# A change to a kernel

A Trainium2 kernel in raw Bass. Each change is traced through the code before it is run; then its result is given, and at the end why.

## The inputs

From the reference program:

~~~python
kernel_name = 'mk_dlrm_tower_d1_rec_r8_031a1e'
~~~

The reference program's inputs, by name, type and shape:

~~~text
dense_ctx: float32 [1024, 16]
ids: int32 [1024, 16]
tbl_0: float32 [1000, 256]
tbl_1: float32 [1250, 256]
tbl_2: float32 [1250, 256]
tbl_3: float32 [1000, 256]
tbl_4: float32 [1000, 256]
tbl_5: float32 [1000, 256]
tbl_6: float32 [1250, 256]
tbl_7: float32 [12500, 256]
tbl_8: float32 [1000, 256]
tbl_9: float32 [1250, 256]
tbl_10: float32 [12500, 256]
tbl_11: float32 [1250, 256]
tbl_12: float32 [12500, 256]
tbl_13: float32 [12500, 256]
tbl_14: float32 [12500, 256]
tbl_15: float32 [12500, 256]
W_top1: float32 [64, 512]
b_top1: float32 [512]
W_top2: float32 [512, 256]
b_top2: float32 [256]
W_top3: float32 [256, 1]
L0_rec_Ws: float32 [3, 16, 256]
L0_rec_bs: float32 [3, 16]
~~~

## The kernel

This version passes the check below.

~~~python
from contextlib import ExitStack
import concourse.bass as bass
from concourse import mybir
ALU = mybir.AluOpType
ACT = mybir.ActivationFunctionType
F32 = mybir.dt.float32
I32 = mybir.dt.int32
AX_X = mybir.AxisListType.X
P = 128
B = 1024
F = 16
E = 256
HALVES = E // P
FE = HALVES * P
TILES = B // P
STEPS = F // 2
LAYERS = 3
CTX = 16
H_IN = LAYERS * F + CTX
H1 = 512
H2 = 256
MAIN = [4 * j for j in range(STEPS)]
RING = sum(MAIN[:STEPS - 1])
SLOT = [sum(MAIN[:j]) if j < STEPS - 1 else MAIN[1] + MAIN[2] for j in range(STEPS)]
GROUP = 4
GROUP_SLOT = [SLOT[j] + GROUP * i for j in range(STEPS) for i in range(MAIN[j] // GROUP)]
ROUNDS = len(GROUP_SLOT) // 4
ROUND_STEP = [min(j for j in range(STEPS) if sum(MAIN[:j + 1]) >= 4 * GROUP * (r + 1)) for r in range(ROUNDS)]
DIAG_ROUND = ROUNDS - 2
ODD_ROUND = ROUNDS + 1
N_ROUND = ROUNDS + 2
BANKS = 5
BANK_OF_PRODUCTS = [(0, 0), (0, 1), (1, 0), (1, 1), (2, 0), (2, 1), (3, 1)]
BANK_ROUND = [1, 3, 6, 7, ODD_ROUND]
BANK_COLS = [GROUP * P] * 4 + [2 * P]
SUM_SLOTS = sum(BANK_COLS) // P
POOL_G_FIRST = [0] * STEPS
POOL_G = [0, 0, 1, 1, 2, 2, 3, 2]
POOL_G_LAST = [0, 1, 2, 3, 3, 4, 4, 4]
GATHERED_AT = [[], [], [0], [1, 2], [3], [4], [], [5, 6, 7]]
N_DVE = STEPS
N_POOL = sum(g > 0 for g in POOL_G)
XBANKS = 4
ACC_OF_BANK = [0, 1, 1, 0, 1]
ACC_OF_PT = 0
SETUP_STEPS = 10
SHARED = 6
def pool_features(t):
    if isinstance(t, int) and t in (0, TILES - 1):
        return POOL_G_LAST if t else POOL_G_FIRST
    return POOL_G
def pool_count(t, j):
    if isinstance(t, int) and t == 0:
        return 0
    return N_POOL * (t - 1) + sum(g > 0 for g in pool_features(t)[:j + 1])
def place(r):
    return r if r < DIAG_ROUND else r + 1
def rounds_of(slots):
    return [i // 4 for i, first in enumerate(GROUP_SLOT) if any(first <= s < first + GROUP for s in slots)]
def last_round(slots, before=ROUNDS):
    return place(max(r for r in rounds_of(slots) if r < before))
def build(nc, dense_ctx, ids, tables, W_top1, b_top1, W_top2, b_top2, W_top3, Ws, bs, out):
    with ExitStack() as ctx:
        def sb(name, shape, dt=F32):
            return ctx.enter_context(nc.sbuf_tensor(name, shape, dt))
        def ps(name, shape, dt=F32):
            return ctx.enter_context(nc.psum_tensor(name, shape, dt))
        def sem(name):
            return ctx.enter_context(nc.semaphore(name))
        idx = sb("idx", [P, 2, F], I32)
        rows = sb("rows", [P, F, E])
        xt = sb("xt", [P, 2, F, FE])
        prod = sb("prod", [P, RING, FE])
        diag = sb("diag", [P, F, FE])
        odd = sb("odd", [P, STEPS, FE])
        relu0 = sb("relu0", [P, SUM_SLOTS, P])
        pt = sb("pt", [P, GROUP * P])
        y = sb("y", [P, 2, F // 4, F // 2, 4 * F])
        h = sb("h", [P, 2, P])
        ident = sb("ident", [P, P])
        fold = sb("fold", [P, 2 * F])
        z0_part = sb("z0_part", [P, P])
        second = sb("second", [P, 1])
        w_rows = sb("w_rows", [LAYERS * F, E])
        w0 = sb("w0", [P, HALVES, 2, 2 * F])
        w0_half = sb("w0_half", [P, HALVES, 2 * F])
        w12 = sb("w12", [P, HALVES, 2 * F])
        bias_all = sb("bias_all", [P, LAYERS * F])
        bias_masked = sb("bias_masked", [P, F])
        bias0 = sb("bias0", [P, 1])
        bias0_2nd = sb("bias0_2nd", [P, 1])
        bias_bank = sb("bias_bank", [P, 3])
        vec_rows = sb("vec_rows", [8, P])
        vec = sb("vec", [P, 8])
        w1 = sb("w1", [H_IN, H1])
        w2 = sb("w2", [P, H1 // P, H2])
        h_t = sb("h_t", [H_IN, P])
        hid1 = sb("hid1", [P, H1 // P, P])
        hid2 = sb("hid2", [P, H2 // P, P])
        score = sb("score", [1, B])
        x_ps = [ps(f"x_ps{i}", [P, 2, FE]) for i in range(XBANKS)]
        acc = [ps(f"acc{i}", [P, GROUP * P]) for i in range(2)]
        p_ps = ps("p_ps", [P, F // 4, 2, F, 4])
        mlp = ps("mlp", [P, H1])
        late_banks = [bank[:, :, :].rearrange("p f e -> p (f e)") for bank in x_ps[1:4]]
        idx_loaded = [sem(f"idx_loaded{i}") for i in range(2)]
        ctx_loaded = [sem(f"ctx_loaded{i}") for i in range(2)]
        weights_loaded = sem("weights_loaded")
        rows_landed = [sem(f"rows_landed{j}") for j in range(STEPS)]
        zeroed = sem("zeroed")
        ident_ready = sem("ident_ready")
        setup_turned = sem("setup_turned")
        setup_copied = sem("setup_copied")
        setup_step = sem("setup_step")
        turned = sem("turned")
        copied = sem("copied")
        squared = sem("squared")
        dve_mult = sem("dve_mult")
        pool_mult = sem("pool_mult")
        odd_mult = sem("odd_mult")
        rounds_done = sem("rounds_done")
        projected = sem("projected")
        relued = sem("relued")
        pt_copied = sem("pt_copied")
        z0_summed = sem("z0_summed")
        z0_copied = sem("z0_copied")
        z0_folded = sem("z0_folded")
        z0_ready = sem("z0_ready")
        p_ready = sem("p_ready")
        y_ready = sem("y_ready")
        y_summed = sem("y_summed")
        y_shared = sem("y_shared")
        h_turned = sem("h_turned")
        h_copied = sem("h_copied")
        hid1_ready = sem("hid1_ready")
        hid1_relued = sem("hid1_relued")
        hid2_ready = sem("hid2_ready")
        hid2_relued = sem("hid2_relued")
        zero_ready = sem("zero_ready")
        score_ready = sem("score_ready")
        score_copied = sem("score_copied")
        out_written = sem("out_written")
        ids_t = ids.rearrange("(t p) f -> t p f", p=P)
        ctx_t = dense_ctx.rearrange("(t p) c -> t p c", p=P)
        def need(eng, semaphore, value):
            if not isinstance(value, int) or value > 0:
                eng.wait_ge(semaphore, value)
        def over_tiles(eng, tile):
            for t in range(3):
                tile(t, t % 2)
            with eng.Fori(0, (TILES - 4) // 2) as pair:
                tile(2 * pair + 3, 1)
                tile(2 * pair + 4, 0)
            tile(TILES - 1, (TILES - 1) % 2)
        def loads(t, parity):
            return 8 * (t - parity) + 16
        def scaled(t, layer, half, i):
            if is_last(t):
                return 4 * t + 3 * (layer - 1) + (3 if half else 2 if i >= F // 4 else 1)
            return 4 * t + 2 * (layer - 1) + half + 1
        def slots_of(j, features, others):
            return [SLOT[j] + 2 * j * f + g for f in features for g in others]
        def free_slots(eng, t, j, slots):
            if j == STEPS - 1:
                eng.wait_ge(rounds_done, N_ROUND * t + last_round(slots, before=ROUNDS - 2) + 1)
            elif not is_first(t):
                eng.wait_ge(rounds_done, N_ROUND * (t - 1) + last_round(slots) + 1)
        def is_first(t):
            return isinstance(t, int) and t == 0
        def is_last(t):
            return isinstance(t, int) and t == TILES - 1
        def exists(t):
            return not isinstance(t, int) or 0 <= t < TILES
        def mlp_bank(t):
            if isinstance(t, int) and t >= TILES - 3:
                return late_banks[t - (TILES - 3)]
            return mlp
        def tower(t, c):
            if is_last(t):
                return (late_banks[2], late_banks[0], acc[0], acc[1])[c][:, 0:P]
            return mlp_bank(t)[:, c * P:(c + 1) * P]
        def chunks(t, n, c):
            return n * t + (c + 1 if is_last(t) else n)
        block = ctx.enter_context(nc.Block())
        @block.sync
        def _(sp):
            sp.dma_start(idx[:, 0, :], ids_t[0]).then_inc(idx_loaded[0], 16)
            sp.dma_start(idx[:, 1, :], ids_t[1]).then_inc(idx_loaded[1], 16)
            sp.dma_start(w_rows[:, :], Ws.rearrange("l o e -> (l o) e")).then_inc(weights_loaded, 16)
            sp.dma_start(vec_rows[0:4, :], b_top1.rearrange("(c p) -> c p", p=P)).then_inc(weights_loaded, 16)
            sp.dma_start(vec_rows[4:6, :], b_top2.rearrange("(c p) -> c p", p=P)).then_inc(weights_loaded, 16)
            sp.dma_start(vec_rows[6:8, :], W_top3.rearrange("(c p) o -> c (p o)", p=P)).then_inc(weights_loaded, 16)
            sp.dma_start(bias_all[:, :], bs.rearrange("l o -> (l o)").partition_broadcast(P)).then_inc(weights_loaded, 16)
            sp.dma_start(w1[:, :], W_top1).then_inc(weights_loaded, 16)
            sp.dma_start(w2[:, :, :], W_top2.rearrange("(c p) n -> p c n", p=P)).then_inc(weights_loaded, 16)
            sp.dma_start(h[:, 0, LAYERS * F:H_IN], ctx_t[0]).then_inc(ctx_loaded[0], 16)
            sp.dma_start(h[:, 1, LAYERS * F:H_IN], ctx_t[1]).then_inc(ctx_loaded[1], 16)
            def load_idx(t, parity):
                sp.wait_ge(turned, STEPS * (t - 1))
                sp.dma_start(idx[:, parity, :], ids_t[t]).then_inc(idx_loaded[parity], 16)
            def load_ctx(t, parity):
                sp.wait_ge(h_turned, t - 1)
                sp.dma_start(h[:, parity, LAYERS * F:H_IN], ctx_t[t]).then_inc(ctx_loaded[parity], 16)
            load_idx(2, 0)
            load_idx(3, 1)
            with sp.Fori(0, TILES // 2 - 2) as pair:
                for parity in range(2):
                    load_idx(2 * pair + 4 + parity, parity)
                    load_ctx(2 * pair + 2 + parity, parity)
            load_ctx(TILES - 2, 0)
            load_ctx(TILES - 1, 1)
            sp.wait_ge(score_copied, TILES)
            sp.dma_start(out.rearrange("b o -> o b"), score[:, :]).then_inc(out_written, 16)
            sp.wait_ge(out_written, 16)
        @block.gpsimd
        def _(pool):
            pool.memset(ident[:, :], 0.0).then_inc(zeroed, 1)
            pool.wait_ge(zeroed, 1)
            pool.affine_select(out=ident[:, :], in_=ident[:, :], compare_op=ALU.not_equal, fill=1.0,
                               base=0, pattern=[[-1, P]], channel_multiplier=1).then_inc(ident_ready, 1)
            def gather(parity, j):
                for f in (2 * j, 2 * j + 1):
                    pool.indirect_dma_start(
                        out=rows[:, f, :], out_offset=None, in_=tables[f],
                        in_offset=bass.IndirectOffsetOnAxis(ap=idx[:, parity, f:f + 1], axis=0),
                    ).then_inc(rows_landed[j], 16)
            def multiply(t, parity, j):
                pool.wait_ge(copied, STEPS * t + j + 1)
                n = pool_features(t)[j]
                free_slots(pool, t, j, slots_of(j, (0, 1), range(n)))
                new_x = xt[:, parity, 2 * j:2 * j + 2, :]
                old_x = xt[:, parity, 0:n, :]
                out_ = prod[:, SLOT[j]:SLOT[j] + MAIN[j], :].rearrange("p (f g) e -> p f g e", f=2)[:, :, 0:n, :]
                if n == 1:
                    pool.tensor_tensor(out_[:, :, 0, :], old_x.to_broadcast([P, 2, FE]), new_x,
                                       ALU.mult).then_inc(pool_mult, 1)
                else:
                    pool.tensor_tensor(out_, old_x.unsqueeze(1).to_broadcast([P, 2, n, FE]),
                                       new_x.unsqueeze(2).to_broadcast([P, 2, n, FE]),
                                       ALU.mult).then_inc(pool_mult, 1)
            def multiply_odd(t, parity):
                pool.wait_ge(copied, STEPS * t + STEPS)
                need(pool, rounds_done, N_ROUND * t)
                by_pair = xt[:, parity, :, :].rearrange("p (j two) e -> p j two e", two=2)
                pool.tensor_tensor(odd[:, :, :], by_pair[:, :, 0, :], by_pair[:, :, 1, :],
                                   ALU.mult).then_inc(odd_mult, 1)
            def tile(t, parity):
                for j in range(STEPS):
                    if j == 2 and exists(t + 1):
                        pool.wait_ge(idx_loaded[1 - parity], loads(t + 1, 1 - parity))
                    if pool_features(t)[j]:
                        multiply(t, parity, j)
                    if j == STEPS - 1 and not is_first(t):
                        multiply_odd(t, parity)
                    if exists(t + 1):
                        for g in GATHERED_AT[j]:
                            if is_first(t):
                                pool.wait_ge(turned, g + 1)
                            gather(1 - parity, g)
                if is_first(t):
                    multiply_odd(t, parity)
            pool.wait_ge(idx_loaded[0], 16)
            for j in range(STEPS):
                gather(0, j)
            over_tiles(pool, tile)
        @block.scalar
        def _(act):
            act.wait_ge(setup_step, 2)
            act.wait_ge(setup_turned, 1)
            for half in range(HALVES):
                turned_w = mlp[:, half * 64:half * 64 + LAYERS * F]
                act.copy(w0[:, half, 0, 0:F], turned_w[:, 0:F])
                act.copy(w0[:, half, 1, F:2 * F], turned_w[:, 0:F])
                act.mul(w0_half[:, half, 0:F], turned_w[:, 0:F], 0.5)
                act.copy(w12[:, half, :], turned_w[:, F:3 * F])
            act.copy(vec[:, :], mlp[:, P:P + 8]).then_inc(setup_copied, 1)
            def features(t, parity, j):
                act.wait_ge(turned, STEPS * t + j + 1)
                if j == 0 and exists(t - 2):
                    act.wait_ge(projected, t - 1)
                    act.wait_ge(odd_mult, t - 1)
                act.copy(xt[:, parity, 2 * j:2 * j + 2, :], x_ps[j % XBANKS][:, :, :]).then_inc(copied, 1)
            def squares(t, parity, q):
                if q == 0:
                    need(act, rounds_done, N_ROUND * (t - 1) + DIAG_ROUND + 1 if exists(t - 1) else 0)
                act.wait_ge(copied, STEPS * t + 2 * q + 2)
                act.activation(diag[:, 4 * q:4 * q + 4, :], xt[:, parity, 4 * q:4 * q + 4, :],
                               ACT.Square).then_inc(squared, 1)
            def relu_bank(t, k):
                act.wait_ge(rounds_done, N_ROUND * t + BANK_ROUND[k] + 1)
                if k == 0 and exists(t - 1):
                    act.wait_ge(z0_summed, t)
                n = BANK_COLS[k] // P
                act.activation(relu0[:, GROUP * k:GROUP * k + n, :].rearrange("p n b -> p (n b)"),
                               acc[ACC_OF_BANK[k]][:, 0:BANK_COLS[k]], ACT.Relu,
                               bias=bias_bank[:, max(k - 2, 0):max(k - 2, 0) + 1], scale=2.0).then_inc(relued, 1)
            def copy_pt(t):
                act.wait_ge(projected, t + 1)
                need(act, p_ready, t)
                act.copy(pt[:, :], acc[ACC_OF_PT][:, :]).then_inc(pt_copied, 1)
            def copy_z0_part(t):
                act.wait_ge(z0_summed, t + 1)
                act.copy(z0_part[:, :], mlp[:, 0:P]).then_inc(z0_copied, 1)
            def copy_z0(t, parity):
                act.wait_ge(z0_folded, t + 1)
                act.wait_ge(ctx_loaded[parity], loads(t, parity))
                act.copy(h[:, parity, 0:F], mlp[:, 0:F]).then_inc(z0_ready, 1)
            def sum_layer(t, parity, layer, half, outputs=F // 2):
                for i in range(outputs):
                    if i == 0 or is_last(t) and half == 0 and i == F // 4:
                        act.wait_ge(y_ready, scaled(t, layer, half, i))
                    o = layer * F + half * (F // 2) + i
                    last = act.activation(y[:, half, :, i, :], y[:, half, :, i, :], ACT.Relu,
                                          bias=bias_all[:, o:o + 1], accum_out=h[:, parity, o:o + 1])
                last.then_inc(y_summed, 1)
            def copy_h(t):
                act.wait_ge(h_turned, t + 1)
                act.copy(h_t[:, :], tower(t, 0)[0:H_IN, :]).then_inc(h_copied, 1)
            def relu_hid1(t):
                for c in range(H1 // P):
                    act.wait_ge(hid1_ready, chunks(t, H1 // P, c))
                    act.activation(hid1[:, c, :], tower(t, c), ACT.Relu,
                                   bias=vec[:, c:c + 1]).then_inc(hid1_relued, 1)
            def relu_hid2(t):
                for c in range(H2 // P):
                    act.wait_ge(hid2_ready, chunks(t, H2 // P, c))
                    act.activation(hid2[:, c, :], tower(t, c), ACT.Relu,
                                   bias=vec[:, 4 + c:5 + c]).then_inc(hid2_relued, 1)
            def copy_score(t):
                act.wait_ge(score_ready, t + 1)
                act.copy(score[:, bass.ts(t, P)], tower(t, 2)[0:1, :]).then_inc(score_copied, 1)
            def tile(t, parity):
                one, two, three = exists(t - 1), exists(t - 2), exists(t - 3)
                other = 1 - parity
                features(t, parity, 3)
                features(t, parity, 4)
                if three:
                    copy_h(t - 3)
                if one:
                    relu_bank(t - 1, 2)
                if two:
                    sum_layer(t - 2, parity, 1, 1)
                features(t, parity, 5)
                if three:
                    relu_hid1(t - 3)
                if one:
                    relu_bank(t - 1, 3)
                features(t, parity, 6)
                if one:
                    relu_bank(t - 1, 4)
                features(t, parity, 7)
                if three:
                    relu_hid2(t - 3)
                squares(t, parity, 0)
                if three:
                    copy_score(t - 3)
                if two:
                    sum_layer(t - 2, parity, 2, 0)
                if exists(t + 1):
                    features(t + 1, other, 0)
                squares(t, parity, 1)
                if one:
                    copy_z0_part(t - 1)
                relu_bank(t, 0)
                if two:
                    sum_layer(t - 2, parity, 2, 1)
                if one:
                    copy_z0(t - 1, other)
                if exists(t + 1):
                    features(t + 1, other, 1)
                copy_pt(t)
                squares(t, parity, 2)
                if exists(t + 1):
                    features(t + 1, other, 2)
                relu_bank(t, 1)
                squares(t, parity, 3)
                if one:
                    sum_layer(t - 1, other, 1, 0)
            def finish(t, parity):
                other = 1 - parity
                relu_bank(t, 2)
                sum_layer(t - 1, other, 1, 1, F // 2 - SHARED)
                copy_h(t - 2)
                relu_bank(t, 3)
                relu_bank(t, 4)
                relu_hid1(t - 2)
                sum_layer(t - 1, other, 2, 0)
                sum_layer(t - 1, other, 2, 1, F // 2 - SHARED)
                relu_hid2(t - 2)
                copy_h(t - 1)
                sum_layer(t, parity, 1, 0)
                sum_layer(t, parity, 1, 1, F // 2 - SHARED)
                copy_score(t - 2)
                relu_hid1(t - 1)
                sum_layer(t, parity, 2, 0)
                relu_hid2(t - 1)
                sum_layer(t, parity, 2, 1, F // 2 - SHARED)
                copy_score(t - 1)
                copy_h(t)
                relu_hid1(t)
                relu_hid2(t)
                copy_score(t)
            for j in range(3):
                features(0, 0, j)
            act.wait_ge(setup_step, SETUP_STEPS)
            over_tiles(act, tile)
            finish(TILES - 1, (TILES - 1) % 2)
        @block.vector
        def _(dve):
            dve.memset(w0[:, :, :, :], 0.0).then_inc(setup_step, 1)
            dve.memset(w0_half[:, :, :], 0.0).then_inc(setup_step, 1)
            dve.memset(h[:, :, H_IN:P], 0.0)
            dve.memset(fold[:, F:2 * F], 0.0)
            steps = [2]
            def link(instruction):
                instruction.then_inc(setup_step, 1)
                steps[0] += 1
                dve.wait_ge(setup_step, steps[0])
            dve.wait_ge(ident_ready, 1)
            dve.wait_ge(weights_loaded, 16 * 7)
            link(dve.tensor_reduce(fold[:, 0:F], ident[:, :].rearrange("p (k o) -> p o k", o=F), AX_X, ALU.add))
            link(dve.tensor_reduce(second[:, :], ident[:, :].rearrange("p (k o) -> p k o", o=2 * F)[:, :, F:2 * F],
                                   mybir.AxisListType.XY, ALU.add))
            link(dve.tensor_tensor(bias_masked[:, :], fold[:, 0:F], bias_all[:, 0:F], ALU.mult))
            link(dve.tensor_reduce(bias0[:, :], bias_masked[:, :], AX_X, ALU.add))
            link(dve.tensor_tensor(bias0_2nd[:, :], bias0[:, :], second[:, :], ALU.mult))
            link(dve.tensor_scalar(bias_bank[:, 0:1], bias0[:, :], 2.0, None, ALU.mult))
            link(dve.tensor_tensor(bias_bank[:, 1:2], bias0[:, :], bias0_2nd[:, :], ALU.add))
            link(dve.scalar_tensor_tensor(out=bias_bank[:, 2:3], in0=bias0_2nd[:, :], scalar=-2.0,
                                          in1=bias_bank[:, 0:1], op0=ALU.mult, op1=ALU.add))
            assert steps[0] == SETUP_STEPS
            def multiply(t, parity, j, feature=None):
                dve.wait_ge(copied, STEPS * t + j + 1)
                g0, g1 = pool_features(t)[j], 2 * j
                free_slots(dve, t, j, slots_of(j, (0, 1) if feature is None else (feature,), range(g0, g1)))
                n = g1 - g0
                out_ = prod[:, SLOT[j]:SLOT[j] + MAIN[j], :].rearrange("p (f g) e -> p f g e", f=2)[:, :, g0:g1, :]
                if feature is None:
                    a = xt[:, parity, g0:g1, :].unsqueeze(1).to_broadcast([P, 2, n, FE])
                    b = x_ps[j % XBANKS][:, :, :].unsqueeze(2).to_broadcast([P, 2, n, FE])
                    dve.tensor_tensor(out_, a, b, ALU.mult).then_inc(dve_mult, 1)
                else:
                    b = x_ps[j % XBANKS][:, feature:feature + 1, :].to_broadcast([P, n, FE])
                    dve.tensor_tensor(out_[:, feature, :, :], xt[:, parity, g0:g1, :], b, ALU.mult).then_inc(dve_mult, 1)
            def copy_z0_part(t):
                dve.wait_ge(z0_summed, t + 1)
                dve.tensor_copy(z0_part[:, :], mlp[:, 0:P]).then_inc(z0_copied, 1)
            def copy_z0(t, parity):
                dve.wait_ge(z0_folded, t + 1)
                dve.wait_ge(ctx_loaded[parity], loads(t, parity))
                dve.tensor_copy(h[:, parity, 0:F], mlp[:, 0:F]).then_inc(z0_ready, 1)
            def scale_layer(t, parity, layer, half):
                if layer == 1 and half == 0:
                    dve.wait_ge(z0_ready, t + 1)
                    dve.wait_ge(p_ready, t + 1)
                if layer == 1:
                    need(dve, y_summed, 4 * t - 1 + half if exists(t - 1) else 0)
                    if half == 1 and is_last(t):
                        dve.wait_ge(y_shared, 2)
                if layer == 2 and half == 0:
                    dve.wait_ge(y_summed, 4 * t + 2)
                    if isinstance(t, int) and t >= TILES - 2:
                        dve.wait_ge(y_shared, 2 * (t - (TILES - 2)) + 1)
                n = F // 4 if is_last(t) and half == 0 else F // 2
                for i in range(0, F // 2, n):
                    o = half * (F // 2) + i
                    a = p_ps[:, :, layer - 1, o:o + n, :].rearrange("p c o i -> p c (o i)")
                    b = h[:, parity, (layer - 1) * F:layer * F]
                    dve.tensor_tensor(y[:, half, :, i:i + n, :].rearrange("p c o (i g) -> p c (o i) g", g=F),
                                      a.unsqueeze(3).to_broadcast([P, F // 4, n * 4, F]),
                                      b.unsqueeze(1).unsqueeze(1).to_broadcast([P, F // 4, n * 4, F]),
                                      ALU.mult).then_inc(y_ready, 1)
            def share_layer(t, parity, layer):
                dve.wait_ge(zero_ready, 1)
                dve.wait_ge(y_ready, scaled(t, layer, 1, F // 2))
                for i in range(F // 2 - SHARED, F // 2):
                    o = layer * F + F // 2 + i
                    last = dve.scalar_tensor_tensor(out=y[:, 1, :, i, :], in0=y[:, 1, :, i, :],
                                                    scalar=bias_all[:, o:o + 1],
                                                    in1=zero.unsqueeze(1).to_broadcast([P, F // 4, 4 * F]),
                                                    op0=ALU.add, op1=ALU.max, accum_out=h[:, parity, o:o + 1])
                last.then_inc(y_shared, 1)
            def tile(t, parity):
                one, two = exists(t - 1), exists(t - 2)
                other = 1 - parity
                if two:
                    scale_layer(t - 2, parity, 1, 1)
                multiply(t, parity, 1)
                multiply(t, parity, 2)
                multiply(t, parity, 3)
                if two:
                    scale_layer(t - 2, parity, 2, 0)
                multiply(t, parity, 4)
                if two:
                    scale_layer(t - 2, parity, 2, 1)
                multiply(t, parity, 5)
                multiply(t, parity, 6)
                if is_last(t):
                    multiply(t, parity, 7, 0)
                if one:
                    scale_layer(t - 1, other, 1, 0)
                if not is_last(t):
                    multiply(t, parity, 7, 0)
                multiply(t, parity, 7, 1)
            def finish(t, parity):
                other = 1 - parity
                dve.memset(zero, 0.0).then_inc(zero_ready, 1)
                scale_layer(t - 1, other, 1, 1)
                share_layer(t - 1, other, 1)
                scale_layer(t - 1, other, 2, 0)
                copy_z0_part(t)
                scale_layer(t - 1, other, 2, 1)
                copy_z0(t, parity)
                share_layer(t - 1, other, 2)
                scale_layer(t, parity, 1, 0)
                scale_layer(t, parity, 1, 1)
                share_layer(t, parity, 1)
                scale_layer(t, parity, 2, 0)
                scale_layer(t, parity, 2, 1)
                share_layer(t, parity, 2)
            zero = x_ps[0][:, 0, 0:1]
            over_tiles(dve, tile)
            finish(TILES - 1, (TILES - 1) % 2)
        @block.tensor
        def _(pe):
            pe.wait_ge(weights_loaded, 16 * 7)
            pe.wait_ge(ident_ready, 1)
            for half in range(HALVES):
                pe.transpose(mlp[:, half * 64:half * 64 + LAYERS * F], w_rows[:, half * P:(half + 1) * P],
                             ident[0:LAYERS * F, 0:LAYERS * F])
            pe.transpose(mlp[:, P:P + 8], vec_rows[:, :], ident[0:8, 0:8]).then_inc(setup_turned, 1)
            def turn(t, j):
                pe.wait_ge(rows_landed[j], 32 * t + 32)
                if j >= XBANKS or exists(t - 1):
                    before = t if j >= XBANKS else t - 1
                    jb = (j - XBANKS) % STEPS
                    pe.wait_ge(copied, STEPS * before + jb + 1)
                    if jb > 0:
                        pe.wait_ge(dve_mult, N_DVE * before + (jb if jb < STEPS - 1 else N_DVE))
                for f in range(2):
                    for half in range(HALVES):
                        last = pe.transpose(x_ps[j % XBANKS][:, f, half * P:(half + 1) * P],
                                            rows[:, 2 * j + f, half * P:(half + 1) * P], ident[:, :])
                last.then_inc(turned, 1)
            def bank_free(t, k):
                if k == 0:
                    need(pe, relued, BANKS * (t - 1) + 4 if exists(t - 1) else 0)
                elif k == 1:
                    need(pe, relued, BANKS * t)
                elif k == 2:
                    pe.wait_ge(relued, BANKS * t + 2)
                elif k == 3:
                    pe.wait_ge(pt_copied, t + 1)
                elif k == 4:
                    pe.wait_ge(relued, BANKS * t + 3)
            def contract(t, k, second_half, groups, weights, cols):
                for half in range(HALVES):
                    for c in range(4):
                        last = pe.matmul(acc[ACC_OF_BANK[k]][32 * c:32 * c + 32, 0:cols], weights[:, half, :],
                                         groups[c][:, :, half * P:(half + 1) * P],
                                         start=(not second_half and half == 0),
                                         stop=((second_half or k == BANKS - 1) and half == HALVES - 1),
                                         tile_position=(0, 32 * c))
                last.then_inc(rounds_done, 1)
            def product_round(t, r):
                j = ROUND_STEP[r]
                bank, second_half = BANK_OF_PRODUCTS[r]
                pe.wait_ge(dve_mult, N_DVE * t + (N_DVE if r == ROUNDS - 1 else j))
                need(pe, pool_mult, pool_count(t, j))
                if not second_half:
                    bank_free(t, bank)
                groups = [prod[:, GROUP_SLOT[4 * r + c]:GROUP_SLOT[4 * r + c] + GROUP, :] for c in range(4)]
                contract(t, bank, second_half, groups, w0[:, :, second_half, :], GROUP * P)
            def diag_round(t):
                pe.wait_ge(squared, 4 * t + 4)
                bank_free(t, 3)
                contract(t, 3, 0, [diag[:, 4 * c:4 * c + 4, :] for c in range(4)], w0_half, GROUP * P)
            def odd_round(t):
                pe.wait_ge(odd_mult, t + 1)
                bank_free(t, 4)
                contract(t, 4, 0, [odd[:, 2 * c:2 * c + 2, :] for c in range(4)], w0[:, :, 0, :], 2 * P)
            def project(t, parity):
                pe.wait_ge(copied, STEPS * t + STEPS)
                pe.wait_ge(relued, BANKS * t + 1)
                for half in range(HALVES):
                    for c in range(4):
                        last = pe.matmul(acc[ACC_OF_PT][32 * c:32 * c + 32, :], w12[:, half, :],
                                         xt[:, parity, 4 * c:4 * c + 4, half * P:(half + 1) * P],
                                         start=(half == 0), stop=(half == HALVES - 1), tile_position=(0, 32 * c))
                last.then_inc(projected, 1)
            def turn_pt(t):
                pe.wait_ge(pt_copied, t + 1)
                need(pe, y_ready, 4 * t)
                for i in range(4):
                    last = pe.transpose(p_ps[:, :, :, :, i].rearrange("p c l o -> p (c l o)"),
                                        pt[:, i * P:(i + 1) * P], ident[:, :])
                last.then_inc(p_ready, 1)
            def sum_z0(t):
                pe.wait_ge(relued, BANKS * (t + 1))
                if exists(t - 2):
                    pe.wait_ge(score_copied, t - 2 if is_last(t) else t - 1)
                for n in range(SUM_SLOTS):
                    c = n % 4
                    last = pe.matmul(mlp[32 * c:32 * c + 32, 0:P], fold[:, :], relu0[:, n, :],
                                     start=(n < 4), stop=(n >= SUM_SLOTS - 4), tile_position=(0, 32 * c))
                last.then_inc(z0_summed, 1)
            def fold_z0(t):
                pe.wait_ge(z0_copied, t + 1)
                pe.matmul(mlp[:, 0:F], z0_part[:, :], fold[:, 0:F], start=True, stop=True).then_inc(z0_folded, 1)
            def turn_h(t, parity, newest):
                pe.wait_ge(ctx_loaded[parity], loads(t, parity))
                pe.wait_ge(y_summed, 4 * t + 4)
                if isinstance(t, int) and t >= TILES - 2:
                    pe.wait_ge(y_shared, 2 * (t - (TILES - 2)) + 2)
                if mlp_bank(t) is mlp:
                    pe.wait_ge(z0_ready, newest + 1)
                pe.transpose(tower(t, 0), h[:, parity, :], ident[:, :]).then_inc(h_turned, 1)
            def top1(t):
                pe.wait_ge(h_copied, t + 1)
                for c in range(H1 // P):
                    pe.matmul(tower(t, c), w1[:, c * P:(c + 1) * P], h_t[:, :],
                              start=True, stop=True).then_inc(hid1_ready, 1)
            def top2(t):
                for m in range(H2 // P):
                    for c in range(H1 // P):
                        if m == 0:
                            pe.wait_ge(hid1_relued, chunks(t, H1 // P, c))
                        last = pe.matmul(tower(t, m), w2[:, c, m * P:(m + 1) * P], hid1[:, c, :],
                                         start=(c == 0), stop=(c == H1 // P - 1))
                    last.then_inc(hid2_ready, 1)
            def top3(t):
                for c in range(H2 // P):
                    pe.wait_ge(hid2_relued, chunks(t, H2 // P, c))
                    last = pe.matmul(tower(t, 2)[0:1, :], vec[:, 6 + c:7 + c], hid2[:, c, :],
                                     start=(c == 0), stop=(c == H2 // P - 1))
                last.then_inc(score_ready, 1)
            def tile(t, parity):
                one, two, three = exists(t - 1), exists(t - 2), exists(t - 3)
                turn(t, 3)
                turn(t, 4)
                if one:
                    product_round(t - 1, 6)
                turn(t, 5)
                if three:
                    top1(t - 3)
                turn(t, 6)
                if one:
                    odd_round(t - 1)
                if three:
                    top2(t - 3)
                turn(t, 7)
                product_round(t, 0)
                if three:
                    top3(t - 3)
                if exists(t + 1):
                    turn(t + 1, 0)
                if one:
                    sum_z0(t - 1)
                product_round(t, 1)
                if one:
                    turn_pt(t - 1)
                product_round(t, 2)
                if one:
                    fold_z0(t - 1)
                if exists(t + 1):
                    turn(t + 1, 1)
                project(t, parity)
                if exists(t + 1):
                    turn(t + 1, 2)
                product_round(t, 3)
                product_round(t, 4)
                if two and not is_last(t):
                    turn_h(t - 2, parity, t - 1)
                diag_round(t)
                if not is_last(t):
                    product_round(t, 5)
            def finish(t, parity):
                product_round(t, 5)
                product_round(t, 6)
                turn_h(t - 2, parity, t - 1)
                odd_round(t)
                top1(t - 2)
                sum_z0(t)
                top2(t - 2)
                fold_z0(t)
                turn_pt(t)
                top3(t - 2)
                turn_h(t - 1, 1 - parity, t)
                top1(t - 1)
                top2(t - 1)
                top3(t - 1)
                turn_h(t, parity, t)
                top1(t)
                top2(t)
                top3(t)
            for j in range(3):
                turn(0, j)
            pe.wait_ge(setup_copied, 1)
            pe.wait_ge(setup_step, SETUP_STEPS)
            over_tiles(pe, tile)
            finish(TILES - 1, (TILES - 1) % 2)
_TABLES = [f"tbl_{f}" for f in range(F)]
_INS = ["dense_ctx", "ids", *_TABLES, "W_top1", "b_top1", "W_top2", "b_top2", "W_top3", "L0_rec_Ws", "L0_rec_bs"]
def kernel(**inputs):
    import numpy as np
    import concourse.bacc as bacc
    from concourse.bass_utils import run_bass_kernel_spmd
    nc = bacc.Bacc("TRN2", target_bir_lowering=False, num_devices=1)
    arrays, args = {}, {}
    for name in _INS:
        a = np.ascontiguousarray(inputs[name])
        arrays[f"in_{name}"] = a
        args[name] = nc.dram_tensor(f"in_{name}", a.shape, mybir.dt.from_np(a.dtype), kind="ExternalInput").ap()
    out = nc.dram_tensor("out", (B, 1), F32, kind="ExternalOutput").ap()
    build(nc, args["dense_ctx"], args["ids"], [args[n] for n in _TABLES], args["W_top1"], args["b_top1"],
          args["W_top2"], args["b_top2"], args["W_top3"], args["L0_rec_Ws"], args["L0_rec_bs"], out)
    r = run_bass_kernel_spmd(nc, [arrays], core_ids=[0])
    return r.results[0]["out"]
~~~

## The check

Each version is built for the chip and then run in the instruction-level simulator with its race detector on. The run must end, and the outputs must be finite and agree with the reference within bounds. A version can fail by a data race, a semaphore race, a deadlock, NaN or inf, wrong values, a read of memory that it has not written, or a refusal by the build. The simulator fills memory that was never written with NaN and refuses most reads of bytes that still belong to an earlier tile.

## Change 1, to the kernel above

~~~diff
--- before.py
+++ after.py
@@ -45,6 +45,7 @@
 ACC_OF_PT = 0
 SETUP_STEPS = 10
 SHARED = 6
+ACT_G = 4
 def pool_features(t):
     if isinstance(t, int) and t in (0, TILES - 1):
         return POOL_G_LAST if t else POOL_G_FIRST
@@ -127,6 +128,7 @@
         z0_folded = sem("z0_folded")
         z0_ready = sem("z0_ready")
         p_ready = sem("p_ready")
+        y_begun = sem("y_begun")
         y_ready = sem("y_ready")
         y_summed = sem("y_summed")
         y_shared = sem("y_shared")
@@ -265,15 +267,16 @@
             over_tiles(pool, tile)
         @block.scalar
         def _(act):
-            act.wait_ge(setup_step, 2)
-            act.wait_ge(setup_turned, 1)
-            for half in range(HALVES):
-                turned_w = mlp[:, half * 64:half * 64 + LAYERS * F]
-                act.copy(w0[:, half, 0, 0:F], turned_w[:, 0:F])
-                act.copy(w0[:, half, 1, F:2 * F], turned_w[:, 0:F])
-                act.mul(w0_half[:, half, 0:F], turned_w[:, 0:F], 0.5)
-                act.copy(w12[:, half, :], turned_w[:, F:3 * F])
-            act.copy(vec[:, :], mlp[:, P:P + 8]).then_inc(setup_copied, 1)
+            def copy_weights():
+                act.wait_ge(setup_step, 2)
+                act.wait_ge(setup_turned, 1)
+                for half in range(HALVES):
+                    turned_w = mlp[:, half * 64:half * 64 + LAYERS * F]
+                    act.copy(w0[:, half, 0, 0:F], turned_w[:, 0:F])
+                    act.copy(w0[:, half, 1, F:2 * F], turned_w[:, 0:F])
+                    act.mul(w0_half[:, half, 0:F], turned_w[:, 0:F], 0.5)
+                    act.copy(w12[:, half, :], turned_w[:, F:3 * F])
+                act.copy(vec[:, :], mlp[:, P:P + 8]).then_inc(setup_copied, 1)
             def features(t, parity, j):
                 act.wait_ge(turned, STEPS * t + j + 1)
                 if j == 0 and exists(t - 2):
@@ -305,7 +308,23 @@
                 act.wait_ge(z0_folded, t + 1)
                 act.wait_ge(ctx_loaded[parity], loads(t, parity))
                 act.copy(h[:, parity, 0:F], mlp[:, 0:F]).then_inc(z0_ready, 1)
+            def begin_layer(t, parity, layer):
+                if layer == 1:
+                    act.wait_ge(z0_ready, t + 1)
+                    act.wait_ge(p_ready, t + 1)
+                else:
+                    act.wait_ge(y_summed, 4 * t + 2)
+                    if isinstance(t, int) and t >= TILES - 2:
+                        act.wait_ge(y_shared, 2 * (t - (TILES - 2)) + 1)
+                for g in range(ACT_G):
+                    z_g = h[:, parity, (layer - 1) * F + g:(layer - 1) * F + g + 1]
+                    for half in range(2):
+                        a = p_ps[:, :, layer - 1, half * (F // 2):(half + 1) * (F // 2), :].rearrange("p c o i -> p c (o i)")
+                        out_ = y[:, half, :, :, :].rearrange("p c o (i g) -> p c (o i) g", g=F)[:, :, :, g]
+                        last = act.mul(out_, a, z_g)
+                last.then_inc(y_begun, 1)
             def sum_layer(t, parity, layer, half, outputs=F // 2):
+                act.wait_ge(y_begun, 2 * t + layer)
                 for i in range(outputs):
                     if i == 0 or is_last(t) and half == 0 and i == F // 4:
                         act.wait_ge(y_ready, scaled(t, layer, half, i))
@@ -340,6 +359,7 @@
                     relu_bank(t - 1, 2)
                 if two:
                     sum_layer(t - 2, parity, 1, 1)
+                    begin_layer(t - 2, parity, 2)
                 features(t, parity, 5)
                 if three:
                     relu_hid1(t - 3)
@@ -369,6 +389,8 @@
                 if exists(t + 1):
                     features(t + 1, other, 1)
                 copy_pt(t)
+                if one:
+                    begin_layer(t - 1, other, 1)
                 squares(t, parity, 2)
                 if exists(t + 1):
                     features(t + 1, other, 2)
@@ -383,13 +405,16 @@
                 copy_h(t - 2)
                 relu_bank(t, 3)
                 relu_bank(t, 4)
+                begin_layer(t - 1, other, 2)
                 relu_hid1(t - 2)
                 sum_layer(t - 1, other, 2, 0)
                 sum_layer(t - 1, other, 2, 1, F // 2 - SHARED)
                 relu_hid2(t - 2)
                 copy_h(t - 1)
+                begin_layer(t, parity, 1)
                 sum_layer(t, parity, 1, 0)
                 sum_layer(t, parity, 1, 1, F // 2 - SHARED)
+                begin_layer(t, parity, 2)
                 copy_score(t - 2)
                 relu_hid1(t - 1)
                 sum_layer(t, parity, 2, 0)
@@ -402,6 +427,7 @@
                 copy_score(t)
             for j in range(3):
                 features(0, 0, j)
+            copy_weights()
             act.wait_ge(setup_step, SETUP_STEPS)
             over_tiles(act, tile)
             finish(TILES - 1, (TILES - 1) % 2)
@@ -465,13 +491,14 @@
                 for i in range(0, F // 2, n):
                     o = half * (F // 2) + i
                     a = p_ps[:, :, layer - 1, o:o + n, :].rearrange("p c o i -> p c (o i)")
-                    b = h[:, parity, (layer - 1) * F:layer * F]
-                    dve.tensor_tensor(y[:, half, :, i:i + n, :].rearrange("p c o (i g) -> p c (o i) g", g=F),
-                                      a.unsqueeze(3).to_broadcast([P, F // 4, n * 4, F]),
-                                      b.unsqueeze(1).unsqueeze(1).to_broadcast([P, F // 4, n * 4, F]),
+                    b = h[:, parity, (layer - 1) * F + ACT_G:layer * F]
+                    out_ = y[:, half, :, i:i + n, :].rearrange("p c o (i g) -> p c (o i) g", g=F)[:, :, :, ACT_G:F]
+                    dve.tensor_tensor(out_, a.unsqueeze(3).to_broadcast([P, F // 4, n * 4, F - ACT_G]),
+                                      b.unsqueeze(1).unsqueeze(1).to_broadcast([P, F // 4, n * 4, F - ACT_G]),
                                       ALU.mult).then_inc(y_ready, 1)
             def share_layer(t, parity, layer):
                 dve.wait_ge(zero_ready, 1)
+                dve.wait_ge(y_begun, 2 * t + layer)
                 dve.wait_ge(y_ready, scaled(t, layer, 1, F // 2))
                 for i in range(F // 2 - SHARED, F // 2):
                     o = layer * F + F // 2 + i
@@ -523,12 +550,12 @@
             finish(TILES - 1, (TILES - 1) % 2)
         @block.tensor
         def _(pe):
-            pe.wait_ge(weights_loaded, 16 * 7)
-            pe.wait_ge(ident_ready, 1)
-            for half in range(HALVES):
-                pe.transpose(mlp[:, half * 64:half * 64 + LAYERS * F], w_rows[:, half * P:(half + 1) * P],
-                             ident[0:LAYERS * F, 0:LAYERS * F])
-            pe.transpose(mlp[:, P:P + 8], vec_rows[:, :], ident[0:8, 0:8]).then_inc(setup_turned, 1)
+            def turn_weights():
+                pe.wait_ge(weights_loaded, 16 * 7)
+                for half in range(HALVES):
+                    pe.transpose(mlp[:, half * 64:half * 64 + LAYERS * F], w_rows[:, half * P:(half + 1) * P],
+                                 ident[0:LAYERS * F, 0:LAYERS * F])
+                pe.transpose(mlp[:, P:P + 8], vec_rows[:, :], ident[0:8, 0:8]).then_inc(setup_turned, 1)
             def turn(t, j):
                 pe.wait_ge(rows_landed[j], 32 * t + 32)
                 if j >= XBANKS or exists(t - 1):
@@ -565,6 +592,9 @@
             def product_round(t, r):
                 j = ROUND_STEP[r]
                 bank, second_half = BANK_OF_PRODUCTS[r]
+                if is_first(t) and r == 0:
+                    pe.wait_ge(setup_copied, 1)
+                    pe.wait_ge(setup_step, SETUP_STEPS)
                 pe.wait_ge(dve_mult, N_DVE * t + (N_DVE if r == ROUNDS - 1 else j))
                 need(pe, pool_mult, pool_count(t, j))
                 if not second_half:
@@ -591,6 +621,7 @@
             def turn_pt(t):
                 pe.wait_ge(pt_copied, t + 1)
                 need(pe, y_ready, 4 * t)
+                need(pe, y_begun, 2 * t)
                 for i in range(4):
                     last = pe.transpose(p_ps[:, :, :, :, i].rearrange("p c l o -> p (c l o)"),
                                         pt[:, i * P:(i + 1) * P], ident[:, :])
@@ -693,10 +724,10 @@
                 top1(t)
                 top2(t)
                 top3(t)
+            pe.wait_ge(ident_ready, 1)
             for j in range(3):
                 turn(0, j)
-            pe.wait_ge(setup_copied, 1)
-            pe.wait_ge(setup_step, SETUP_STEPS)
+            turn_weights()
             over_tiles(pe, tile)
             finish(TILES - 1, (TILES - 1) % 2)
 _TABLES = [f"tbl_{f}" for f in range(F)]
~~~

### Trace

1. The diff, in order.
   - `ACT_G = 4` and semaphore `y_begun` are new.
   - ACT's weight copies (mlp to `w0`, `w0_half`, `w12`, `vec`) become `copy_weights()`, called after `features(0, 0, 0..2)`.
   - `begin_layer` is new on ACT. It reads `p_ps` and `h`, writes y columns g = 0..3, and increments `y_begun`.
   - `sum_layer` and `share_layer` wait for `y_begun`.
   - `begin_layer` is called in ACT's `tile` and `finish`.
   - DVE's `scale_layer` now covers g = 4..15.
   - PE's weight transposes become `turn_weights()`, after `turn(0, 0..2)`.
   - The setup waits move into `product_round(0, 0)`.
   - `turn_pt` waits for `y_begun` 2t.

2. Does the moved setup lose a wait? PE waits `ident_ready` before `turn(0, 0)`. `turn_weights` keeps `weights_loaded` 112. ACT does features 0..2, then waits `setup_step` 2 and `setup_turned` 1. The first reader of `w0` is `product_round(0, 0)`, which waits `setup_copied` 1 and `setup_step` 10. Later readers of `w12`, `w0_half`, `fold` and the `h` padding follow it on PE. The mlp bank is next written by `sum_z0(0)`, also later. Closed.

3. Can startup hang? PE's `turn(0, 3)` needs nothing from ACT. `turn(0, 4)` needs `copied` 1, and `turn(0, 5)` needs `copied` 2 and `dve_mult` 1. ACT passes `copy_weights` once PE has issued `turn_weights`, which precedes tile 0. DVE's setup waits on neither, and `multiply(0, 1)` needs `copied` 2, supplied by features before the weight copies. No cycle.

4. Shapes and values. `p_ps` is [P, 4, 2, 16, 4], which is 512 fp32 and exactly one 2 KiB bank. For one layer and half, `a` is [P, 4, 32]. The y view is [P, 4, 32, 16] and picking g gives [P, 4, 32] at step 16. DVE writes [P, 4, 32, 12], or n * 4 = 16 rows in the last tile's half 0. Both use z column `(layer - 1) * F + g`, so 4 + 12 covers 16 columns. The per-partition scale matches the [128,1] pointer operand that the ScalarE page allows. fp32 throughout; values agree.

5. Who writes z before `begin_layer` reads it? Layer 1 uses h 0..3, covered by `z0_ready` t+1. Layer 2 uses h 16..19, written by ACT's half 0 sums; `y_summed` 4t+2 covers them. DVE's shared outputs are i = 2..7 of half 1, not these columns.

6. Is y overwritten too soon? Layer 2 waits for both layer 1 sums, and for t = 6, 7 also `y_shared` 1 and 3. Layer 1 for a middle tile t-1 waits `z0_ready` t, incremented by ACT's `copy_z0`, which follows `sum_layer(t - 2, parity, 2, 1)` in ACT's strict FIFO. For t = 7 the earlier user also includes `share_layer(6, 1..2)` on DVE. `z0_ready` 8 comes before `share_layer(6, 2)`, so it does not cover this. However, `copy_h(6)` precedes `begin_layer(7, 1)` and waits `h_turned` 7, whose `turn_h(6)` waits `y_summed` 28 and `y_shared` 2. Closed by that chain.

7. Counts of `y_begun`: tile t gives 2t+1 and 2t+2. `sum_layer(t, 1, ...)` waits 2t+1 and layer 2 waits 2t+2, each with its `begin_layer` earlier on ACT. For t = 0 these are 1 and 2; for t = 4, 9 and 10; for t = 7, 15 and 16. `share_layer(6, 1)` waits 13, already issued in tile 7. Only ACT increments it, so no different increment can satisfy a wait.

8. Does `finish` hang? `begin_layer(6, 2)` needs `y_summed` 26 (its own earlier sum) and `y_shared` 1. DVE's share needs `y_begun` 13 and `y_ready` 26, both reachable. `relu_bank(7, 4)` is issued before it, so `relued` 40 releases `sum_z0(7)`. `turn_pt(7)` needs `y_ready` 28 and `y_begun` 14, reachable. `begin_layer(7, 2)` needs `y_summed` 30 and `y_shared` 3; `share_layer(7, 1)` needs `y_begun` 15 and `y_ready` 31. No cycle.

9. PE against the new `p_ps` reader: `turn_pt(t)` waits `y_ready` 4t and `y_begun` 2t, so PE rewrites the bank only after both readers of tile t-1. In the other direction, layer 1 waits `p_ready` t+1. Closed.

10. ACT against DVE on `p_ps`. DVE reads it in `scale_layer`: `a = p_ps[:, :, layer - 1, o:o + n, :]`. ACT reads it in `last = act.mul(out_, a, z_g)`. Is there any order between the two? For layer 1 of tile 0, DVE waits `z0_ready` 1 and `p_ready` 1, and ACT waits the same two. For layer 2, DVE waits `y_summed` 2 and ACT waits `y_summed` 2. In the tail, both wait `y_summed` 26 and `y_shared` 1. `y_begun` is waited on by `sum_layer`, `share_layer` and `turn_pt`, never by `scale_layer`. `begin_layer` never waits `y_ready`. Nothing orders the pair.

11. Does that overlap matter when both only read? All 128 partitions and the same single bank are involved. The Trainium skill's page "PSUM — Partial Sum Buffer" states that ScalarE and VectorE on the same bank and quadrant at once collide, reads against reads included, with different addresses giving no protection. Different layers or halves of `p_ps` therefore do not separate them.

12. Did the earlier version contain such a pair? DVE's `multiply` reads old features `g0`..2j-1, needing only `copied` 8t+j, yet waits `copied` 8t+j+1. The extra count is the ACT copy of the very `x_ps` bank that DVE then reads. The hid1 waits take all chunks when they share one bank. `p_ps` had only DVE as its reader. The unordered two-reader bank is new here.

13. How likely is overlap in time? DVE covers 4 * 32 * 12 = 1536 elements per half. ACT issues eight multiplies of 128 elements behind the same release. In layer 2, the event releasing both is ACT's own sum, so both can start nearly together. It repeats for each tile.

14. Weighing: setup, values, y reuse, counts and progress all close. The remaining fault is the same-bank access by ACT and DVE on `p_ps`, first possible at tile 0's layer 1 and very likely by layer 2. The forecast is a PSUM bank conflict reported as a race; doubt remains only over whether the check counts two reads.

Verdict before the run: it fails with a data race (chance of passing: 30 in 100).

### Result

The version failed with a data race.

~~~text
PsumBankConflict: PSUM bank conflict (core 0): Activation READ(p_ps) and the earlier DVE READ(p_ps) both use PSUM bank 6, partitions 0-31, and nothing orders them: the earlier instruction is DVE instruction #30 and engine Activation is only synchronized with DVE instructions through #25.
Prior Instruction I-1543 : DVE TensorTensor out=[dt.float32@y_set+2052:[[4096, 128], [16, 128], [1, 12]]] in=[dt.float32@p_ps_set+32:[[512, 128], [128, 4], [1, 32], [0, 12]], dt.float32@h_set+4:[[256, 128], [0, 4], [0, 32], [1, 12]]] op=AluOpType.mult  update:S[y_ready]++1
Current Instruction I-705 : ACT Activation wait:S[p_ready]>=1 out=[dt.float32@y_set:[[4096, 128], [16, 128]]] in=[dt.float32@p_ps_set:[[512, 128], [128, 4], [1, 32]], 0, dt.float32@h_set:[[256, 128], [1, 1]], 0] func=ActivationFunctionType.Identity 
~~~

## Trying a fix

Step 10 found it. In bank 6, partitions 0-31, ACT's I-705 is `begin_layer(0, 0, 1)` and DVE's I-1543, instruction #30, is `scale_layer`; waiting for `p_ready` 1 leaves Activation synchronized only through #25. `scale_layer` must wait for `y_begun` in both layers.

~~~diff
--- before.py
+++ after.py
@@ -488,4 +488,6 @@
                     if isinstance(t, int) and t >= TILES - 2:
                         dve.wait_ge(y_shared, 2 * (t - (TILES - 2)) + 1)
+                if half == 0:
+                    dve.wait_ge(y_begun, 2 * t + layer)
                 n = F // 4 if is_last(t) and half == 0 else F // 2
                 for i in range(0, F // 2, n):
~~~

DVE's reads of each layer now follow ACT's. ACT's next reads follow DVE's through `y_ready` before layer 2 and through `turn_pt` and `p_ready` before the next tile. The new risk is a cycle: `begin_layer(t - 1, other, 1)` needs `copy_pt(t)` and `features(t + 1, other, 1)`, whose PE work needs at most `dve_mult` 8t+5, already supplied by then. In `finish`, counts 14 to 16 are reachable. A hidden second fault remains possible. Chance of passing: 87 in 100.

The patched version passed the check.

The run confirms that the added wait clears the reported conflict without a deadlock or a new race; the patched version was not run on a chip. It cures the fault. ACT's reads of a layer and DVE's can no longer overlap, the overlap given up; the split of columns and the moved setup stay. "must wait for `y_begun`" is too strong: an order with DVE's reads first would also separate the readers. `need(pe, y_begun, 2 * t)` is now redundant, because `y_ready` 4t follows that count.

## Why change 1 failed

The deciding rule, from the Trainium skill's PSUM page, is that accesses by two engines to one bank and quadrant need an order, reads against reads included. Before the change DVE alone read `p_ps`, and `p_ready` and `y_ready` ordered it with PE's writes.

A chip would be harmed when the reads overlap: that page measured the error and wrong read data for ScalarE against VectorE reads. This kernel on a chip: not run.

The trace in hindsight. Steps 10 and 11 decided it, and both hold. The result settles the doubt in step 14 "over whether the check counts two reads": it does. The pair is in tile 0, layer 1, which step 14 gave as first possible. Step 13's timing for layer 2 was an estimate, and the message does not test it. Step 14 named no second fault, and the patched version showed none in the check.

To carry over. When a change moves part of an engine's work to another engine, check every PSUM bank that both now access: accesses by two engines to one bank and quadrant need an order, ScalarE and VectorE reads included though neither writes, and a common start semaphore gives none.
